# Head-output transpose of the first token chunk moved from TensorE to VectorE, with the decay-weight transpose given its own turn in the rotating PSUM banks

A Trainium2 kernel in raw Bass, reviewed for correctness before it was run.

## The reference

~~~python
import numpy as np
import jax
import jax.numpy as jnp
def _softmax(x, axis=-1):
    return jax.nn.softmax(x, axis=axis)
def _gelu(x):
    return jax.nn.gelu(x, approximate=True)
def _silu(x):
    return jax.nn.silu(x)
def _sigmoid(x):
    return jax.nn.sigmoid(x)
def _layernorm(x, axis=-1, eps=1e-05):
    m = jnp.mean(x, axis=axis, keepdims=True)
    v = jnp.var(x, axis=axis, keepdims=True)
    return (x - m) / jnp.sqrt(v + eps)
def _scatter_add(tgt, idx, src, axis=0):
    return tgt.at[idx].add(src)
def _segment_sum(src, seg, n):
    return jax.ops.segment_sum(src, seg, n)
kernel_name = 'mk_prb_d1_jaxref_r4_551a56'
def setup_inputs(seed: int=0):
    np.random.seed(seed)
    _w = jnp.asarray
    def _L0_attn_setup():
        import jax, jax.numpy as jnp
        import numpy as np
        EPS = 1e-06
        CAP = 15.0
        NH = 8
        def soft_cap(x, cap=CAP):
            return cap * jnp.tanh(x / cap)
        def _mlstm_scan(q, k, v, i_pre, f_pre):
            B, S, nh, DQ = q.shape
            DV = v.shape[-1]
            scale = DQ ** (-0.5)
            def step(carry, xs):
                C, n, m = carry
                q_t, k_t, v_t, i_t, f_t = xs
                f_log = jax.nn.log_sigmoid(f_t)
                m_new = jnp.maximum(f_log + m, i_t)
                F = jnp.exp(f_log + m - m_new)
                I = jnp.exp(i_t - m_new)
                C_new = F[..., None, None] * C + (I[..., None] * k_t)[..., :, None] * v_t[..., None, :]
                n_new = F[..., None] * n + I[..., None] * k_t
                qs = q_t * scale
                h_num = jnp.einsum('bhd,bhdv->bhv', qs, C_new)
                qn = jnp.einsum('bhd,bhd->bh', qs, n_new)
                denom = jnp.maximum(jnp.abs(qn), jnp.exp(-m_new)) + EPS
                h = h_num / denom[..., None]
                return ((C_new, n_new, m_new), h)
            C0 = jnp.zeros((B, nh, DQ, DV), q.dtype)
            n0 = jnp.zeros((B, nh, DQ), q.dtype)
            m0 = jnp.zeros((B, nh), q.dtype)
            to_s = lambda a: jnp.moveaxis(a, 1, 0)
            (Cf, nf, mf), hs = jax.lax.scan(step, (C0, n0, m0), (to_s(q), to_s(k), to_s(v), to_s(i_pre), to_s(f_pre)))
            return (jnp.moveaxis(hs, 0, 1), (Cf, nf, mf))
        def _multihead_norm(h, gamma):
            h32 = h.astype(jnp.float32)
            mu = jnp.mean(h32, axis=-1, keepdims=True)
            var = jnp.mean((h32 - mu) ** 2, axis=-1, keepdims=True)
            hn = (h32 - mu) * jax.lax.rsqrt(var + EPS)
            return (hn * gamma).astype(h.dtype)
        def _reference_tuple_inner(x, Wq, Wk, Wv, Wog, Wig, big, Wfg, bfg, gamma, Wout):
            B, S, D = x.shape
            q = x @ Wq.T
            k = x @ Wk.T
            v = x @ Wv.T
            o_preact = x @ Wog.T
            i_pre = soft_cap(x @ Wig.T + big)
            f_pre = soft_cap(x @ Wfg.T + bfg)
            q = q.reshape(B, S, NH, -1)
            k = k.reshape(B, S, NH, -1)
            v = v.reshape(B, S, NH, -1)
            h, state = _mlstm_scan(q, k, v, i_pre, f_pre)
            h_norm = _multihead_norm(h, gamma).reshape(B, S, -1)
            h_out = jax.nn.sigmoid(o_preact) * h_norm
            y = h_out @ Wout.T
            return (y, *state)
        key = jax.random.key(seed)
        ks = jax.random.split(key, 12)
        B, S, D = (2, 512, 512)
        QK, V = (D // 2, D)
        DHV = V // NH
        s = lambda fan_in: 1.0 / np.sqrt(fan_in)
        return {'x': jax.random.normal(ks[0], (B, S, D), jnp.float32), 'Wq': jax.random.normal(ks[1], (QK, D), jnp.float32) * s(D), 'Wk': jax.random.normal(ks[2], (QK, D), jnp.float32) * s(D), 'Wv': jax.random.normal(ks[3], (V, D), jnp.float32) * s(D), 'Wog': jax.random.normal(ks[4], (V, D), jnp.float32) * s(D), 'Wig': jax.random.normal(ks[5], (NH, D), jnp.float32) * s(D), 'big': jax.random.normal(ks[6], (NH,), jnp.float32) * 0.1, 'Wfg': jax.random.normal(ks[7], (NH, D), jnp.float32) * s(D), 'bfg': jax.random.normal(ks[8], (NH,), jnp.float32) * 0.1 + 3.0, 'gamma': jnp.ones((NH, DHV), jnp.float32), 'Wout': jax.random.normal(ks[9], (D, V), jnp.float32) * s(V)}
    _L0_attn_in = _L0_attn_setup()
    def _L0_ffn_setup():
        import jax, jax.numpy as jnp
        import numpy as np
        DIM_IN = 512
        DIM_HIDDEN = 2048
        key = jax.random.key(seed)
        k_x, k_g, k_u, k_d = jax.random.split(key, 4)
        s_in = 1.0 / np.sqrt(DIM_IN)
        s_hid = 1.0 / np.sqrt(DIM_HIDDEN)
        x = jax.random.normal(k_x, (4, 512, DIM_IN), dtype=jnp.float32)
        w_gate = jax.random.uniform(k_g, (DIM_HIDDEN, DIM_IN), jnp.float32, -s_in, s_in)
        w_up = jax.random.uniform(k_u, (DIM_HIDDEN, DIM_IN), jnp.float32, -s_in, s_in)
        w_down = jax.random.uniform(k_d, (DIM_IN, DIM_HIDDEN), jnp.float32, -s_hid, s_hid)
        return {'x': x, 'w_gate': w_gate, 'w_up': w_up, 'w_down': w_down}
    _L0_ffn_in = _L0_ffn_setup()
    _d = {'L0_attn_x': _L0_attn_in['x'], 'L0_attn_Wq': _L0_attn_in['Wq'], 'L0_attn_Wk': _L0_attn_in['Wk'], 'L0_attn_Wv': _L0_attn_in['Wv'], 'L0_attn_Wog': _L0_attn_in['Wog'], 'L0_attn_Wig': _L0_attn_in['Wig'], 'L0_attn_big': _L0_attn_in['big'], 'L0_attn_Wfg': _L0_attn_in['Wfg'], 'L0_attn_bfg': _L0_attn_in['bfg'], 'L0_attn_gamma': _L0_attn_in['gamma'], 'L0_attn_Wout': _L0_attn_in['Wout'], 'L0_ffn_w_gate': _L0_ffn_in['w_gate'], 'L0_ffn_w_up': _L0_ffn_in['w_up'], 'L0_ffn_w_down': _L0_ffn_in['w_down']}
    _x0 = _d['L0_attn_x']
    _d['L0_attn_x'] = jax.random.normal(jax.random.fold_in(jax.random.key(seed), 1), (8, 1024, 512), dtype=_x0.dtype)
    del _x0
    return _d
def reference(L0_attn_x, L0_attn_Wq, L0_attn_Wk, L0_attn_Wv, L0_attn_Wog, L0_attn_Wig, L0_attn_big, L0_attn_Wfg, L0_attn_bfg, L0_attn_gamma, L0_attn_Wout, L0_ffn_w_gate, L0_ffn_w_up, L0_ffn_w_down):
    def _L0_attn_ref(x, Wq, Wk, Wv, Wog, Wig, big, Wfg, bfg, gamma, Wout):
        import jax, jax.numpy as jnp
        import numpy as np
        EPS = 1e-06
        CAP = 15.0
        NH = 8
        def soft_cap(x, cap=CAP):
            return cap * jnp.tanh(x / cap)
        def _mlstm_scan(q, k, v, i_pre, f_pre):
            B, S, nh, DQ = q.shape
            DV = v.shape[-1]
            scale = DQ ** (-0.5)
            def step(carry, xs):
                C, n, m = carry
                q_t, k_t, v_t, i_t, f_t = xs
                f_log = jax.nn.log_sigmoid(f_t)
                m_new = jnp.maximum(f_log + m, i_t)
                F = jnp.exp(f_log + m - m_new)
                I = jnp.exp(i_t - m_new)
                C_new = F[..., None, None] * C + (I[..., None] * k_t)[..., :, None] * v_t[..., None, :]
                n_new = F[..., None] * n + I[..., None] * k_t
                qs = q_t * scale
                h_num = jnp.einsum('bhd,bhdv->bhv', qs, C_new)
                qn = jnp.einsum('bhd,bhd->bh', qs, n_new)
                denom = jnp.maximum(jnp.abs(qn), jnp.exp(-m_new)) + EPS
                h = h_num / denom[..., None]
                return ((C_new, n_new, m_new), h)
            C0 = jnp.zeros((B, nh, DQ, DV), q.dtype)
            n0 = jnp.zeros((B, nh, DQ), q.dtype)
            m0 = jnp.zeros((B, nh), q.dtype)
            to_s = lambda a: jnp.moveaxis(a, 1, 0)
            (Cf, nf, mf), hs = jax.lax.scan(step, (C0, n0, m0), (to_s(q), to_s(k), to_s(v), to_s(i_pre), to_s(f_pre)))
            return (jnp.moveaxis(hs, 0, 1), (Cf, nf, mf))
        def _multihead_norm(h, gamma):
            h32 = h.astype(jnp.float32)
            mu = jnp.mean(h32, axis=-1, keepdims=True)
            var = jnp.mean((h32 - mu) ** 2, axis=-1, keepdims=True)
            hn = (h32 - mu) * jax.lax.rsqrt(var + EPS)
            return (hn * gamma).astype(h.dtype)
        def _reference_tuple_inner(x, Wq, Wk, Wv, Wog, Wig, big, Wfg, bfg, gamma, Wout):
            B, S, D = x.shape
            q = x @ Wq.T
            k = x @ Wk.T
            v = x @ Wv.T
            o_preact = x @ Wog.T
            i_pre = soft_cap(x @ Wig.T + big)
            f_pre = soft_cap(x @ Wfg.T + bfg)
            q = q.reshape(B, S, NH, -1)
            k = k.reshape(B, S, NH, -1)
            v = v.reshape(B, S, NH, -1)
            h, state = _mlstm_scan(q, k, v, i_pre, f_pre)
            h_norm = _multihead_norm(h, gamma).reshape(B, S, -1)
            h_out = jax.nn.sigmoid(o_preact) * h_norm
            y = h_out @ Wout.T
            return (y, *state)
        return _reference_tuple_inner(x, Wq, Wk, Wv, Wog, Wig, big, Wfg, bfg, gamma, Wout)[0]
    def _L0_ffn_ref(x, w_gate, w_up, w_down):
        import jax, jax.numpy as jnp
        import numpy as np
        DIM_IN = 512
        DIM_HIDDEN = 2048
        gate = jnp.einsum('bsd,hd->bsh', x, w_gate)
        up = jnp.einsum('bsd,hd->bsh', x, w_up)
        gated = jax.nn.silu(gate) * up
        return jnp.einsum('bsh,dh->bsd', gated, w_down)
    x = L0_attn_x
    xn = _layernorm(x, axis=-1)
    x = x + _L0_attn_ref(xn, L0_attn_Wq, L0_attn_Wk, L0_attn_Wv, L0_attn_Wog, L0_attn_Wig, L0_attn_big, L0_attn_Wfg, L0_attn_bfg, L0_attn_gamma, L0_attn_Wout) + _L0_ffn_ref(xn, L0_ffn_w_gate, L0_ffn_w_up, L0_ffn_w_down)
    return x
_drawn_inputs = setup_inputs
def setup_inputs(seed=0):
    import zlib
    import numpy as np
    out = dict(_drawn_inputs(seed))
    spreads = {'L0_attn_gamma': (1.0, 0.2)}
    factors = {'L0_attn_big': 64.0}
    for name, (base, spread) in spreads.items():
        noise = np.random.default_rng([zlib.crc32(name.encode()), seed]).standard_normal(out[name].shape)
        drawn = base * np.exp(spread * noise) if base else spread * noise
        out[name] = jnp.asarray(drawn.astype(out[name].dtype))
    for name, factor in factors.items():
        out[name] = (out[name] * factor).astype(out[name].dtype)
    return out
~~~

## The kernel before

This version passed the check below.

Parts that the change does not touch are left out, as marked.

~~~python
from contextlib import ExitStack
import concourse.bass as bass
from concourse import mybir
ALU = mybir.AluOpType
ACT = mybir.ActivationFunctionType
AX = mybir.AxisListType
F32 = mybir.dt.float32
F32R = mybir.dt.float32r
F16 = mybir.dt.float16
BF16 = mybir.dt.bfloat16
I32 = mybir.dt.int32
R_MAX = bass.bass_isa.ReduceOp.max
P = 128
D = 512
KC = D // P
BATCH, SEQ = 8, 1024
BLOCK = 256
NCH = BLOCK // P
NB = BATCH * SEQ // BLOCK
PER_SEQ = SEQ // BLOCK
NH, DQ, DV = 8, 32, 64
NG = 2
HG = NH // NG
assert HG == KC
VW = DV + 2
GW = HG * VW
HID = 2048
NJ = HID // P
GR = 40
G_LOW = 64
NU = 2 * NH * DQ
XS = 2.0 ** 8
WS = 2.0 ** 14
HS = 2.0 ** -50
OS = 2.0 ** 10
QKS = 2.0 ** 5
CAP = 15.0
LN_EPS, EPS = 1e-5, 1e-6
USES = (["gates", "q", "k", "v0", "v1", "ffn0", "ffn1", "ffn2", "ffn3", "ffn4", "wbc", "kT", "ffn5", "o0",
         "ffn6", "st0", "ffn7", "ffn8", "st1", "ffn9", "ffn10", "st2", "ffn11", "hoT0", "ffn12", "st3", "o1",
         "ffn13", "att0", "ffn14", "ffn15", "hoT1", "att1"])
NUSE = len(USES)
assert NUSE % 3 == 0
def bank_no(name):
    return USES.index(name) % 3
def uses_told(b, before=NUSE):
    return len(USES[b:before:3])
AFTER = {j: [] for j in range(NJ)}
AFTER[0] = ["stack3"]
AFTER[2] = ["stats"]
AFTER[3] = ["wT"]
AFTER[4] = ["wbc", "kT", "es0"]
AFTER[5] = ["o0", "mean_var"]
AFTER[6] = ["es1", "pv0"]
AFTER[6] += ["xn0"]
AFTER[7] = ["turn00", "turn01"]
AFTER[8] = ["es2", "pv1", "center0", "turn02"]
AFTER[9] = ["scale0", "turn03", "xn1"]
AFTER[10] = ["heads0", "es3", "pv2"]
AFTER[11] = ["hoT0", "turn10"]
AFTER[12] = ["pv3", "o1", "center1"]
AFTER[13] = ["att0", "scale1", "turn11"]
AFTER[14] = ["heads1", "turn12", "turn13"]
AFTER[15] = ["hoT1", "xT0", "xT1"]
UNIT_IN = {j + 1: int(step[-1]) for j in AFTER for step in AFTER[j] if step.startswith("pv")}
WCOLS = {"gates": KC * GR, "qk": KC * NU, "v": KC * D, "o": KC * D, "g": KC * HID, "u": KC * HID, "out": KC * D,
         "d": NJ * D}
WNAMES = list(WCOLS)
PIECES = {n: 4 if c > 4096 else 1 for n, c in WCOLS.items()}
ROUNDS = [["gates", "qk", "v", "o"], ["g"], ["u"], ["out"], ["d"]]
SMALL_COLS = sum(WCOLS[n] for n in ROUNDS[0])
POOL_LOW = {"v": 1, "o": 1, "g": 3, "u": 2, "out": 1}
# ... lines 73 to 80 left out
NPIECES = sum(PIECES.values())
NS = len(WNAMES)
START = 1
TURNS = 16
DVE_OWN = 58
# ... lines 86 to 95 left out
def mlstm_mlp_kernel(nc, x, w_dram, gate_bias, gamma, out):
    ctx = ExitStack()
    with ctx:
        def sb(name, shape, dt):
            return ctx.enter_context(nc.sbuf_tensor(name, shape, dt))
        def pb(name):
            return ctx.enter_context(nc.psum_tensor(name, [P, 512], F32))
        def sem(name):
            return ctx.enter_context(nc.semaphore(name))
# ... lines 105 to 186 left out
        HB = 3
# ... lines 188 to 215 left out
        first_xt = sem("first_xt")
        x_loaded = sem("x_loaded")
        out_stored = sem("out_stored")
        res_copied = sem("res_copied")
        res_done = sem("res_done")
        work_full = sem("work_full")
        work_free = [sem(f"work_free{n}") for n in range(3)]
        stats_ready = sem("stats_ready")
        factors_ready = sem("factors_ready")
        xn_ready = sem("xn_ready")
        xn_turned = sem("xn_turned")
        xt_hi = sem("xt_hi")
        wT_full = sem("wT_full")
        wtok_ready = sem("wtok_ready")
        xt_ready = sem("xt_ready")
        gates_low = sem("gates_low")
        log_f_ready = sem("log_f_ready")
        rows_ready = sem("rows_ready")
        we_ready = sem("we_ready")
        parts_ready = sem("parts_ready")
        pair_ready = sem("pair_ready")
        e_full = sem("e_full")
        s_full = sem("s_full")
        exp_done = sem("exp_done")
        p_ready = sem("p_ready")
        qk_hi = sem("qk_hi")
# ... lines 242 to 271 left out
        def staged(name, k):
            if name == "gates":
                return stage[name].rearrange("p (k f) -> p k f", k=KC)
            return piece(name, stage[name], k)
        def bank(name):
            return work[bank_no(name)]
        def free_of(name):
            return work_free[bank_no(name)]
        def wait_bank(eng, i, name):
            n, b = USES.index(name), bank_no(name)
            eng.wait_ge(work_free[b], START + i * uses_told(b) + uses_told(b, n))
        def wait_full(eng, i, name):
            eng.wait_ge(work_full, i * NUSE + USES.index(name) + 1)
        def wait_drained(eng, i, name):
            b = bank_no(name)
            eng.wait_ge(work_free[b], START + i * uses_told(b) + uses_told(b, USES.index(name)) + 1)
        block = ctx.enter_context(nc.Block())
        x_blocks = x.rearrange("(i c p) d -> i p c d", c=NCH, p=P)
        out_blocks = out.rearrange("(i c p) d -> i p c d", c=NCH, p=P)
        @block.sync
        def _(sp):
# ... lines 293 to 308 left out
            with sp.Fori(0, NB) as i:
                sp.wait_ge(res_copied, NCH * (i + 1))
                sp.dma_start(xin, x_blocks[bass.ds((i + 1) % NB, 1), :, :, :]).then_inc(x_loaded, 16)
                sp.wait_ge(res_done, START + NCH * (i + 1))
                sp.dma_start(out_blocks[bass.ds(i, 1), :, :, :], res).then_inc(out_stored, 16)
            sp.wait_ge(x_loaded, 16 * (NB + 1))
            sp.wait_ge(out_stored, START + 16 * NB)
        @block.gpsimd
        def _(pool):
# ... lines 318 to 399 left out
            with pool.Fori(0, NB) as i:
# ... lines 401 to 408 left out
                for j in range(NJ):
                    pool.wait_ge(h_hi, i * NJ + j + 1)
                    g.tensor_tensor(hh[:, j % HB, 1, :], tt[:, j % 2, :], hh[:, j % HB, 0, :],
                                    ALU.subtract).then_inc(h_ready, 1)
                    for step in AFTER[j]:
                        if step.startswith("es"):
                            k = int(step[-1])
                            pool.wait_ge(exp_done, START + i * 4 + k + 1)
                            own.step(g.tensor_tensor(begun[0:1, 15:16], half_pow[0:1, 0:1], half_pow[0:1, 1:2],
                                                     ALU.add))
# ... lines 419 to 432 left out
        def _(act):
            s = nc.scalar
            def high_parts(r):
                act.wait_ge(w_scaled, r + 1)
                for name in ROUNDS[r]:
# ... lines 438 to 444 left out
                    for k in range(PIECES[name]):
                        w = staged(name, k)
                        if k >= dve_pieces(name):
                            s.activation(w, w, ACT.Copy, scale=scale).then_inc(w_in_place, 1)
                            act.wait_ge(w_in_place, pool_split_before(name, k - dve_pieces(name)) + 1)
                            s.activation(part(name, 0, k), w, ACT.Copy).then_inc(w_hi, 1)
                        else:
                            s.activation(part(name, 0, k), w, ACT.Copy, scale=scale).then_inc(w_hi, 1)
            def x_high(i, c, src):
                s.activation(xt[:, :, 0, c * P:(c + 1) * P], src.rearrange("p (k t) -> p k t", k=KC),
                             ACT.Copy).then_inc(xt_hi, 1)
            def norm_x(i, c):
                act.wait_ge(factors_ready, i + 1)
# ... lines 458 to 469 left out
            with act.Fori(0, NB) as i:
                own = Count(act_own, 2)
                wait_full(act, i, "gates")
                s.activation(lf[0:GR, :], bank("gates")[G_LOW:G_LOW + GR, 0:BLOCK], ACT.Copy).then_inc(gates_low, 1)
                wait_drained(act, i, "gates")
                own.step(s.activation(tg[0:GR, :], lf[0:GR, :], ACT.Tanh, bias=bias[:, 0:1],
                                      scale=unscale[0:GR, 0:1]))
# ... lines 477 to 481 left out
                s.activation(at["qs"], bank("q")[:, :], ACT.Copy,
                             scale=unscale[:, NS:NS + 1]).then_inc(free_of("q"), 1)
                wait_full(act, i, "k")
                s.activation(at["kf"], bank("k")[:, :], ACT.Copy,
                             scale=unscale[:, sc["qk"]:sc["qk"] + 1]).then_inc(free_of("k"), 1)
                wait_drained(act, i, "k")
                s.activation(qp[:, 0, :, :], qs, ACT.Copy, scale=unscale[:, NS + 2:NS + 3]).then_inc(qk_hi, 1)
                s.activation(kp[:, 0, :, :], kf, ACT.Copy, scale=unscale[:, NS + 2:NS + 3]).then_inc(qk_hi, 1)
                for c in range(NCH):
                    wait_full(act, i, f"v{c}")
                    s.activation(v[:, c, :, 0:DV], bank(f"v{c}")[:, :].rearrange("p (h e) -> p h e", h=NH), ACT.Copy,
                                 scale=unscale[:, sc["v"]:sc["v"] + 1]).then_inc(free_of(f"v{c}"), 1)
                act.wait_ge(out_stored, START + 16 * i)
                act.wait_ge(x_loaded, 16 * (i + 1))
                for c in range(NCH):
                    s.activation(res[:, c, :], xin[:, c, :], ACT.Copy).then_inc(res_copied, 1)
                for j in range(NJ):
                    wait_full(act, i, f"ffn{j}")
                    if j >= 2:
                        act.wait_ge(h_ready, i * NJ + j - 1)
                    s.activation(tt[:, j % 2, :], bank(f"ffn{j}")[:, 0:BLOCK], ACT.Tanh,
                                 scale=unscale[:, sc["g"]:sc["g"] + 1]).then_inc(tanh_done, 1)
                    wait_drained(act, i, f"ffn{j}")
                    s.activation(hh[:, j % HB, 0, :], tt[:, j % 2, :], ACT.Copy).then_inc(h_hi, 1)
                    if j == 2:
                        act.wait_ge(rows_ready, i + 1)
                        s.activation(we[0:72, :], wr[0:72, :], ACT.Exp).then_inc(we_ready, 1)
                    for step in AFTER[j]:
                        k = int(step[-1]) if step[-1].isdigit() else 0
                        if step == "wT":
                            act.wait_ge(wT_full, i + 1)
                            s.activation(at["wtok"], o_bank[:, GW:GW + NCH * 72], ACT.Copy).then_inc(wtok_ready, 1)
                        elif step.startswith("es"):
                            act.wait_ge(e_full, i * 4 + k + 1)
                            if k >= 2:
                                act.wait_ge(pv_full, i * 4 + k - 1)
                            s.activation(pm[:, k % 2, :], e_bank[:, :], ACT.Exp).then_inc(exp_done, 1)
                        elif step in ("o0", "o1"):
                            wait_full(act, i, step)
                            act.wait_ge(ho_ready, START + i * NCH + k)
                            s.activation(to, bank(step)[:, :], ACT.Tanh,
                                         scale=unscale[:, sc["o"]:sc["o"] + 1]).then_inc(free_of(step), 1)
                        elif step.startswith("pv"):
                            act.wait_ge(pv_full, i * 4 + k + 1)
                            act.wait_ge(ho_ready, START + i * NCH + k // 2)
                            s.activation(num[:, HG * (k % 2):HG * (k % 2) + HG, :],
                                         o_bank[:, 0:GW].rearrange("p (h e) -> p h e", h=HG),
                                         ACT.Copy).then_inc(num_ready, 1)
                        elif step.startswith("center"):
                            act.wait_ge(centered, i * NCH + k + 1)
                            s.activation(sq, num[:, :, 0:DV], ACT.Square).then_inc(squared, 1)
                        elif step.startswith("hoT"):
                            wait_full(act, i, step)
                            s.activation(ho[:, 0, :, :], bank(step)[:, :].rearrange("p (k t) -> p k t", k=KC),
                                         ACT.Copy).then_inc(ho_hi, 1)
                        elif step.startswith("xn"):
                            act.wait_ge(xn_turned, START + i * NCH * TURNS + k * TURNS)
                            norm_x(i + 1, k)
                        elif step.startswith("xT"):
                            act.wait_ge(xn_turned, START + i * NCH * TURNS + (k + 1) * TURNS)
                            s.activation(xt[:, :, 0, k * P:(k + 1) * P], xnt[:, k, :, :], ACT.Copy).then_inc(xt_hi, 1)
                own.close()
        @block.vector
        def _(dve):
# ... lines 546 to 582 left out
            def low_parts(r):
                for name in ROUNDS[r]:
                    if name in ("u", "d"):
                        dve.wait_ge(w_split, split_before(name))
                        dve.wait_ge(w_split_pool, pool_split_before("u" if name == "u" else "out"))
                    for k in range(dve_pieces(name)):
                        dve.wait_ge(w_hi, pieces_before(name, k) + 1)
                        d.scalar_tensor_tensor(out=part(name, 1, k), in0=staged(name, k),
                                               scalar=wscale[:, sc[name]:sc[name] + 1], in1=part(name, 0, k),
                                               op0=ALU.mult, op1=ALU.subtract).then_inc(w_split, 1)
            def stats(step):
                for c in range(NCH):
                    step(d.bn_stats(bn6[:, c, :], xin[:, c, :]))
            def means():
                for c in range(NCH):
                    d.bn_aggr(mean_var[:, c, :], bn6[:, c, :]).then_inc(stats_ready, 1)
            def x_low(i, c, src):
                dve.wait_ge(xt_hi, NCH * i + c + 1)
                d.tensor_tensor(xt[:, :, 1, c * P:(c + 1) * P], src, xt[:, :, 0, c * P:(c + 1) * P],
                                ALU.subtract).then_inc(xt_ready, 1)
            maxima(0)
            scales(0)
# ... lines 605 to 642 left out
            d.tensor_scalar(unscale[:, NS + 1:NS + 2], unscale[:, NS + 1:NS + 2], 2.0 ** 5 / WS, None,
                            ALU.mult).then_inc(w_unscaled, 1)
            low_parts(3)
            low_parts(4)
            def add_mlstm(i, c):
                wait_full(dve, i, f"att{c}")
                dve.wait_ge(res_copied, i * NCH + c + 1)
                d.scalar_tensor_tensor(out=res[:, c, :], in0=bank(f"att{c}")[:, :],
                                       scalar=unscale[:, sc["out"]:sc["out"] + 1], in1=res[:, c, :],
                                       op0=ALU.mult, op1=ALU.add).then_inc(free_of(f"att{c}"), 1)
            with dve.Fori(0, NB) as i:
                own = Count(dve_own, DVE_OWN)
                def stack(h):
                    rows = slice(h * DQ, (h + 1) * DQ)
                    for n, (q_part, k_part) in enumerate(((0, 0), (1, 0), (0, 1))):
                        to_ = slice((h + n) % HG * DQ, ((h + n) % HG + 1) * DQ)
                        d.tensor_copy(qq[to_, :, h, :], qp[rows, q_part, :, :]).then_inc(stacks_ready, 1)
                        d.tensor_copy(kk[to_, :, h, :], kp[rows, k_part, :, :]).then_inc(stacks_ready, 1)
                dve.wait_ge(gates_low, i + 1)
                d.tensor_tensor(lf[0:GR, :], bank("gates")[0:GR, 0:BLOCK], lf[0:GR, :],
                                ALU.add).then_inc(free_of("gates"), 1)
                dve.wait_ge(log_f_ready, i + 1)
                own.step(d.tensor_scalar(lf[0:NH, :], lf[0:NH, :], -1.0, None, ALU.mult))
                own.step(d.tensor_scalar(ip[0:NH, :], tg[0:NH, :], CAP, None, ALU.mult))
                own.settle(dve, i)
# ... lines 668 to 688 left out
                d.tensor_tensor(pair_l[96:96 + NH, :], aa[0:NH, :], a_hi[0:NH, :].bitcast(F32),
                                ALU.subtract).then_inc(parts_ready, 1)
                dve.wait_ge(qk_hi, 2 * (i + 1))
                own.step(d.scalar_tensor_tensor(out=qp[:, 1, :, :], in0=qs, scalar=unscale[:, NS + 2:NS + 3],
# ... lines 693 to 699 left out
                for j in range(NJ):
# ... lines 701 to 705 left out
                    d.scalar_tensor_tensor(out=tt[:, j % 2, :], in0=tt[:, j % 2, :], scalar=HS,
                                           in1=b[:, BLOCK:2 * BLOCK], op0=ALU.mult,
                                           op1=ALU.mult).then_inc(free_of(f"ffn{j}"), 1)
                    for step in AFTER[j]:
                        k_ = int(step[-1]) if step[-1].isdigit() else 0
# ... lines 711 to 715 left out
                        elif step == "wT":
# ... lines 717 to 719 left out
                            d.tensor_tensor(we_r[32:32 + NH, :], we[0:NH, :], we_r[0:NH, :].bitcast(F32),
                                            ALU.subtract).then_inc(we_split, 1)
                        elif step == "mean_var":
                            means()
                        elif step == "wbc":
                            wb = bank("wbc")[:, :].rearrange("p (g t) -> p g t", g=NG)
                            wait_full(dve, i, "wbc")
                            wait_drained(dve, i, "q")
                            d.tensor_tensor(at["qi"], at["qs"], bank("wbc")[:, :], ALU.mult).then_inc(qi_ready, 1)
                            d.tensor_copy(decay, wb[:, :, P - 1:BLOCK:P]).then_inc(free_of("wbc"), 1)
                        elif step == "kT":
                            wait_full(dve, i, "kT")
                            dve.wait_ge(wtok_ready, i + 1)
                            d.tensor_tensor(kt[:, :, :].rearrange("p c (h e) -> p c h e", h=NH),
                                            bank("kT")[:, :].rearrange("p (c h e) -> p c h e", c=NCH, h=NH),
                                            wtok[:, :, 32:32 + NH].unsqueeze(3).broadcast_to((P, NCH, NH, DQ)),
                                            ALU.mult).then_inc(free_of("kT"), 1)
                        elif step.startswith("es"):
                            dve.wait_ge(s_full, i * 4 + k_ + 1)
                            dve.wait_ge(masked, i * 4 + k_ + 1)
                            d.scalar_tensor_tensor(out=pm[:, k_ % 2, :], in0=s_bank[:, :],
                                                   scalar=unscale[:, NS + 3:NS + 4], in1=pm[:, k_ % 2, :],
                                                   op0=ALU.mult, op1=ALU.mult).then_inc(p_ready, 1)
                        elif step.startswith("pv"):
                            c, g = k_ // 2, k_ % 2
                            wait_full(dve, i, f"st{k_}")
                            wait_drained(dve, i, "wbc")
                            d.tensor_tensor(upd, own_head[:, :], bank(f"st{k_}")[:, 0:GW],
                                            ALU.mult).then_inc(free_of(f"st{k_}"), 1)
                            wait_drained(dve, i, f"st{k_}")
                            d.scalar_tensor_tensor(out=state[:, g, :], in0=state[:, g, :],
                                                   scalar=decay[:, g, c:c + 1], in1=upd, op0=ALU.mult,
                                                   op1=ALU.add).then_inc(state_ready, 1)
                            if k_ == 3:
                                dve.wait_ge(state_ready, START + i * 5 + 4)
                                d.tensor_scalar(at["state"], at["state"], keep[:, bass.ds(i + 1, 1)], None,
                                                ALU.mult).then_inc(state_ready, 1)
                        elif step.startswith("center"):
                            dve.wait_ge(num_ready, START + i * 4 + 2 * k_ + 2)
                            own.step(d.tensor_reduce(hsum, num[:, :, 0:DV], AX.X, ALU.add))
                            own.settle(dve, i)
                            own.step(d.tensor_scalar(mu, hsum, 1.0 / DV, None, ALU.mult))
                            own.settle(dve, i)
                            d.tensor_tensor(num[:, :, 0:DV], num[:, :, 0:DV],
                                            mu.unsqueeze(2).broadcast_to((P, NH, DV)),
                                            ALU.subtract).then_inc(centered, 1)
                            own.step(d.scalar_tensor_tensor(out=den, in0=num[:, :, DV], scalar=-1.0,
                                                            in1=wtok[:, k_, 64:64 + NH], op0=ALU.mult, op1=ALU.max))
# ... lines 768 to 773 left out
                        elif step.startswith("scale"):
                            dve.wait_ge(squared, i * NCH + k_ + 1)
                            own.step(d.tensor_reduce(vsum, sq, AX.X, ALU.add))
                            own.settle(dve, i)
# ... lines 778 to 782 left out
                        elif step.startswith("heads"):
                            dve.wait_ge(rd_ready, i * NCH + k_ + 1)
                            own.step(d.scalar_tensor_tensor(out=fac, in0=rden, scalar=OS, in1=rd, op0=ALU.mult,
                                                            op1=ALU.mult))
                            own.settle(dve, i)
                            own.step(d.tensor_tensor(num[:, :, 0:DV], num[:, :, 0:DV],
                                                     fac.unsqueeze(2).broadcast_to((P, NH, DV)), ALU.mult))
                            own.settle(dve, i)
                            wait_drained(dve, i, f"o{k_}")
                            d.scalar_tensor_tensor(out=hof.rearrange("p (h e) -> p h e", h=NH),
                                                   in0=to.rearrange("p (h e) -> p h e", h=NH), scalar=1.0,
                                                   in1=num[:, :, 0:DV], op0=ALU.add,
                                                   op1=ALU.mult).then_inc(ho_ready, 1)
                        elif step.startswith("hoT"):
                            dve.wait_ge(ho_hi, i * NCH + k_ + 1)
                            d.tensor_tensor(ho[:, 1, :, :], bank(step)[:, :].rearrange("p (k t) -> p k t", k=KC),
                                            ho[:, 0, :, :], ALU.subtract).then_inc(free_of(step), 1)
                        elif step.startswith("turn"):
                            c = int(step[-2])
                            dve.wait_ge(xn_ready, NCH * (i + 1) + c + 1)
                            tokens = slice(k_ * 32, (k_ + 1) * 32)
                            for r in range(P // 32):
                                features = xn[tokens, :].rearrange("t (k r f) -> t r k f", k=KC, f=32)[:, r, :, :]
                                d.transpose(xnt[r * 32:(r + 1) * 32, c, :, tokens], features).then_inc(xn_turned, 1)
                        elif step.startswith("xT"):
                            x_low(i + 1, k_, xnt[:, k_, :, :])
                        elif step == "att0":
                            add_mlstm(i, 0)
                for c in range(NCH):
                    if c == 1:
                        add_mlstm(i, 1)
                    dve.wait_ge(acc_full, i * NCH + c + 1)
                    wait_drained(dve, i, f"att{c}")
                    d.scalar_tensor_tensor(out=res[:, c, :], in0=acc[c][:, :], scalar=unscale[:, NS + 1:NS + 2],
                                           in1=res[:, c, :], op0=ALU.mult, op1=ALU.add).then_inc(res_done, 1)
                own.close()
        @block.tensor
        def _(pe):
            t = nc.tensor
            def three(dst, w, a, first, last):
                t.matmul(dst, w[0], a[0], start=first, stop=False, skip_group_check=True)
                t.matmul(dst, w[0], a[1], start=False, stop=False, skip_group_check=True)
                return t.matmul(dst, w[1], a[0], start=False, stop=last, skip_group_check=True)
            def by_feature(dst, w, f0, f1):
                for k in range(KC):
                    mm_ = three(dst, (w[:, 0, k, f0:f1], w[:, 1, k, f0:f1]), (xt[:, k, 0, :], xt[:, k, 1, :]),
                                k == 0, k == KC - 1)
                return mm_
            def by_token(dst, c, w):
                span = slice(c * P, (c + 1) * P)
                for k in range(KC):
                    mm_ = three(dst, (xt[:, k, 0, span], xt[:, k, 1, span]), (w[:, 0, k, :], w[:, 1, k, :]),
                                k == 0, k == KC - 1)
                return mm_
            pe.wait_ge(consts, 1)
            for c in range(NCH):
                pe.wait_ge(xn_ready, c + 1)
                for k in range(KC):
                    tr = t.transpose((e_bank, s_bank)[c][:, k * P:(k + 1) * P], xn[:, k * P:(k + 1) * P],
                                     ident[:, :])
                tr.then_inc(first_xt, 1)
            with pe.Fori(0, NB) as i:
                def down(j):
                    pe.wait_ge(h_ready, i * NJ + j + 1)
                    for c in range(NCH):
                        if j == 0:
                            pe.wait_ge(res_done, START + i * NCH)
                        span = slice(c * P, (c + 1) * P)
                        h = hh[:, j % HB, :, :]
                        mm_ = three(acc[c][:, :], (h[:, 0, span], h[:, 1, span]), (w_d[:, 0, j, :], w_d[:, 1, j, :]),
                                    j == 0, j == NJ - 1)
                        if j == NJ - 1:
                            mm_.then_inc(acc_full, 1)
                def project(c):
                    wait_drained(pe, i, f"hoT{c}")
                    for n in range(KC):
                        mm_ = three(bank(f"att{c}")[:, :], (ho[:, 0, n, :], ho[:, 1, n, :]),
                                    (w_out[:, 0, n, :], w_out[:, 1, n, :]), n == 0, n == KC - 1)
                    mm_.then_inc(work_full, 1)
                pe.wait_ge(xt_ready, NCH * (i + 1))
                wait_bank(pe, i, "gates")
                for k in range(KC):
                    t.matmul(bank("gates")[0:G_LOW + GR, 0:BLOCK], w_gates[:, k, :], xt[:, k, 0, :], start=(k == 0),
                             stop=(k == KC - 1), skip_group_check=True)
                    mm_ = t.matmul(bank("gates")[0:GR, 0:BLOCK], w_gates[:, k, 0:GR], xt[:, k, 1, :], start=False,
                                   stop=(k == KC - 1), skip_group_check=True)
                mm_.then_inc(work_full, 1)
                for name, f in (("q", 0), ("k", NH * DQ)):
                    wait_bank(pe, i, name)
                    for g in range(NG):
                        mm_ = by_feature(bank(name)[:, g * BLOCK:(g + 1) * BLOCK], w_qk, f + g * P, f + (g + 1) * P)
                    mm_.then_inc(work_full, 1)
                for c in range(NCH):
                    wait_bank(pe, i, f"v{c}")
                    by_token(bank(f"v{c}")[:, :], c, w_v).then_inc(work_full, 1)
                for j in range(NJ):
                    name = f"ffn{j}"
                    wait_bank(pe, i, name)
                    if j in UNIT_IN:
                        pe.wait_ge(p_ready, START + i * 4 + UNIT_IN[j] + 1)
                    for k in range(KC):
                        if j in UNIT_IN:
# ... lines 885 to 890 left out
                        three(bank(name)[:, 0:BLOCK], (w_g[:, 0, k, j * P:(j + 1) * P], w_g[:, 1, k, j * P:(j + 1) * P]),
                              (xt[:, k, 0, :], xt[:, k, 1, :]), k == 0, k == KC - 1)
                    by_feature(bank(name)[:, BLOCK:2 * BLOCK], w_u, j * P, (j + 1) * P).then_inc(work_full, 1)
                    if j >= 2:
                        down(j - 2)
                    for step in AFTER[j]:
                        k = int(step[-1]) if step[-1].isdigit() else 0
                        if step in USES:
                            wait_bank(pe, i, step)
                        if step == "wT":
                            pe.wait_ge(we_ready, i + 1)
                            for c in range(NCH):
                                tr = t.transpose(o_bank[:, GW + c * 72:GW + (c + 1) * 72],
                                                 we[0:72, c * P:(c + 1) * P], ident[0:72, 0:72])
                            tr.then_inc(wT_full, 1)
                        elif step == "wbc":
                            pe.wait_ge(we_split, i + 1)
                            for g in range(NG):
                                mm_ = t.matmul(bank(step)[:, g * BLOCK:(g + 1) * BLOCK], spread[0:GR, g, :],
                                               we_r[:, :], start=True, stop=True)
                            mm_.then_inc(work_full, 1)
                        elif step == "kT":
                            wait_drained(pe, i, "k")
                            for c in range(NCH):
                                for g in range(NG):
                                    n = c * NG + g
                                    tr = t.transpose(bank(step)[:, n * P:(n + 1) * P], kf[:, g, c * P:(c + 1) * P],
                                                     ident[:, :])
                            tr.then_inc(work_full, 1)
                        elif step.startswith("es"):
                            c, g = k // 2, k % 2
                            span = slice(c * P, (c + 1) * P)
                            pe.wait_ge(pair_ready, i * NCH + c + 1)
                            pe.wait_ge(exp_done, START + i * 4 + k)
                            t.matmul(e_bank[:, :], pair_l[:, span], pair_r[:, g * HG:(g + 1) * HG, :], start=True,
                                     stop=True).then_inc(e_full, 1)
                            pe.wait_ge(stacks_ready, (i + 1) * 6 * HG)
                            pe.wait_ge(p_ready, START + i * 4 + k)
                            for h in range(HG):
                                mm_ = t.matmul(s_bank[:, h * P:(h + 1) * P], kk[:, g, h, span], qq[:, g, h, span],
                                               start=True, stop=True)
                            mm_.then_inc(s_full, 1)
                        elif step in ("o0", "o1"):
                            by_token(bank(step)[:, :], k, w_o).then_inc(work_full, 1)
                        elif step.startswith("pv"):
                            c, g = k // 2, k % 2
                            span = slice(c * P, (c + 1) * P)
                            pe.wait_ge(qi_ready, i + 1)
                            pe.wait_ge(state_ready, START + i * 5 + (k - 1 if c else 0))
                            pe.wait_ge(num_ready, START + i * 4 + k)
                            t.matmul(o_bank[:, 0:GW], qi[:, g, span], state[:, g, :], start=True, stop=False,
                                     skip_group_check=True)
                            wait_drained(pe, i, f"v{c}")
                            wait_bank(pe, i, f"st{k}")
                            wait_drained(pe, i, "kT")
                            t.matmul(bank(f"st{k}")[:, 0:GW], kt[:, c, g * P:(g + 1) * P],
                                     v[:, c, g * HG:(g + 1) * HG, :], start=True,
                                     stop=True).then_inc(work_full, 1)
                        elif step.startswith("hoT"):
                            pe.wait_ge(ho_ready, START + i * NCH + k + 1)
                            for n in range(KC):
                                tr = t.transpose(bank(step)[:, n * P:(n + 1) * P], hof[:, n * P:(n + 1) * P],
                                                 ident[:, :])
                            tr.then_inc(work_full, 1)
                        elif step == "att0":
                            project(0)
                down(NJ - 2)
                down(NJ - 1)
                wait_bank(pe, i, "att1")
                project(1)
def kernel(L0_attn_x, L0_attn_Wq, L0_attn_Wk, L0_attn_Wv, L0_attn_Wog, L0_attn_Wig, L0_attn_big, L0_attn_Wfg,
# ... lines 962 to 982 left out
    ap = {n: nc.dram_tensor(f"{n}_dram", a.shape, F32, kind="ExternalInput").ap() for n, a in arrays.items()}
    out = nc.dram_tensor("out_dram", (BATCH * SEQ, D), F32, kind="ExternalOutput").ap()
# ... lines 985 to 988 left out
~~~

## The change

The change takes the transposes of chunk 0's normalised head output off TensorE. VectorE now turns `hof` in 32x32 blocks into `xnt[:, 1]`, which is idle until the next block's second chunk is turned. ScalarE and VectorE then split the result into `ho` high and low parts from SBUF. The bank turn that `hoT0` gives up goes to `wT`, so the decay-weight transposes leave the tail of `o_bank` and use the common full/free protocol in place of `wT_full` and `wtok_ready`.

~~~diff
--- before.py
+++ after.py
@@ -35,10 +35,10 @@
 OS = 2.0 ** 10
 QKS = 2.0 ** 5
 CAP = 15.0
 LN_EPS, EPS = 1e-5, 1e-6
-USES = (["gates", "q", "k", "v0", "v1", "ffn0", "ffn1", "ffn2", "ffn3", "ffn4", "wbc", "kT", "ffn5", "o0",
-         "ffn6", "st0", "ffn7", "ffn8", "st1", "ffn9", "ffn10", "st2", "ffn11", "hoT0", "ffn12", "st3", "o1",
+USES = (["gates", "q", "k", "v0", "v1", "ffn0", "ffn1", "ffn2", "ffn3", "wT", "ffn4", "wbc", "kT", "ffn5", "o0",
+         "ffn6", "st0", "ffn7", "ffn8", "st1", "ffn9", "ffn10", "st2", "ffn11", "ffn12", "st3", "o1",
          "ffn13", "att0", "ffn14", "ffn15", "hoT1", "att1"])
 NUSE = len(USES)
 assert NUSE % 3 == 0
 def bank_no(name):
@@ -55,10 +55,10 @@
 AFTER[6] += ["xn0"]
 AFTER[7] = ["turn00", "turn01"]
 AFTER[8] = ["es2", "pv1", "center0", "turn02"]
 AFTER[9] = ["scale0", "turn03", "xn1"]
-AFTER[10] = ["heads0", "es3", "pv2"]
-AFTER[11] = ["hoT0", "turn10"]
+AFTER[10] = ["heads0", "es3", "pv2", "hoTurn0", "hoTurn1"]
+AFTER[11] = ["hoTurn2", "hoTurn3", "hoT0", "turn10"]
 AFTER[12] = ["pv3", "o1", "center1"]
 AFTER[13] = ["att0", "scale1", "turn11"]
 AFTER[14] = ["heads1", "turn12", "turn13"]
 AFTER[15] = ["hoT1", "xT0", "xT1"]
@@ -224,10 +224,10 @@
         factors_ready = sem("factors_ready")
         xn_ready = sem("xn_ready")
         xn_turned = sem("xn_turned")
         xt_hi = sem("xt_hi")
-        wT_full = sem("wT_full")
-        wtok_ready = sem("wtok_ready")
+        ho_turned = sem("ho_turned")
+        ho_split = sem("ho_split")
         xt_ready = sem("xt_ready")
         gates_low = sem("gates_low")
         log_f_ready = sem("log_f_ready")
         rows_ready = sem("rows_ready")
@@ -508,10 +508,10 @@
                         s.activation(we[0:72, :], wr[0:72, :], ACT.Exp).then_inc(we_ready, 1)
                     for step in AFTER[j]:
                         k = int(step[-1]) if step[-1].isdigit() else 0
                         if step == "wT":
-                            act.wait_ge(wT_full, i + 1)
-                            s.activation(at["wtok"], o_bank[:, GW:GW + NCH * 72], ACT.Copy).then_inc(wtok_ready, 1)
+                            wait_full(act, i, "wT")
+                            s.activation(at["wtok"], bank("wT")[:, 0:NCH * 72], ACT.Copy).then_inc(free_of("wT"), 1)
                         elif step.startswith("es"):
                             act.wait_ge(e_full, i * 4 + k + 1)
                             if k >= 2:
                                 act.wait_ge(pv_full, i * 4 + k - 1)
@@ -529,9 +529,12 @@
                                          ACT.Copy).then_inc(num_ready, 1)
                         elif step.startswith("center"):
                             act.wait_ge(centered, i * NCH + k + 1)
                             s.activation(sq, num[:, :, 0:DV], ACT.Square).then_inc(squared, 1)
-                        elif step.startswith("hoT"):
+                        elif step == "hoT0":
+                            act.wait_ge(ho_turned, (i + 1) * TURNS)
+                            s.activation(ho[:, 0, :, :], xnt[:, 1, :, :], ACT.Copy).then_inc(ho_hi, 1)
+                        elif step == "hoT1":
                             wait_full(act, i, step)
                             s.activation(ho[:, 0, :, :], bank(step)[:, :].rearrange("p (k t) -> p k t", k=KC),
                                          ACT.Copy).then_inc(ho_hi, 1)
                         elif step.startswith("xn"):
@@ -651,8 +654,13 @@
                                        scalar=unscale[:, sc["out"]:sc["out"] + 1], in1=res[:, c, :],
                                        op0=ALU.mult, op1=ALU.add).then_inc(free_of(f"att{c}"), 1)
             with dve.Fori(0, NB) as i:
                 own = Count(dve_own, DVE_OWN)
+                def turn(dst, src, q, turned):
+                    tokens = slice(q * 32, (q + 1) * 32)
+                    for r in range(P // 32):
+                        features = src[tokens, :].rearrange("t (k r f) -> t r k f", k=KC, f=32)[:, r, :, :]
+                        d.transpose(dst[r * 32:(r + 1) * 32, :, tokens], features).then_inc(turned, 1)
                 def stack(h):
                     rows = slice(h * DQ, (h + 1) * DQ)
                     for n, (q_part, k_part) in enumerate(((0, 0), (1, 0), (0, 1))):
                         to_ = slice((h + n) % HG * DQ, ((h + n) % HG + 1) * DQ)
@@ -728,9 +736,9 @@
                             d.tensor_tensor(at["qi"], at["qs"], bank("wbc")[:, :], ALU.mult).then_inc(qi_ready, 1)
                             d.tensor_copy(decay, wb[:, :, P - 1:BLOCK:P]).then_inc(free_of("wbc"), 1)
                         elif step == "kT":
                             wait_full(dve, i, "kT")
-                            dve.wait_ge(wtok_ready, i + 1)
+                            wait_drained(dve, i, "wT")
                             d.tensor_tensor(kt[:, :, :].rearrange("p c (h e) -> p c h e", h=NH),
                                             bank("kT")[:, :].rearrange("p (c h e) -> p c h e", c=NCH, h=NH),
                                             wtok[:, :, 32:32 + NH].unsqueeze(3).broadcast_to((P, NCH, NH, DQ)),
                                             ALU.mult).then_inc(free_of("kT"), 1)
@@ -792,19 +800,24 @@
                             d.scalar_tensor_tensor(out=hof.rearrange("p (h e) -> p h e", h=NH),
                                                    in0=to.rearrange("p (h e) -> p h e", h=NH), scalar=1.0,
                                                    in1=num[:, :, 0:DV], op0=ALU.add,
                                                    op1=ALU.mult).then_inc(ho_ready, 1)
-                        elif step.startswith("hoT"):
+                        elif step.startswith("hoTurn"):
+                            if k_ == 0:
+                                dve.wait_ge(ho_ready, START + i * NCH + 1)
+                            turn(xnt[:, 1, :, :], hof, k_, ho_turned)
+                        elif step == "hoT0":
+                            dve.wait_ge(ho_hi, i * NCH + 1)
+                            d.tensor_tensor(ho[:, 1, :, :], xnt[:, 1, :, :], ho[:, 0, :, :],
+                                            ALU.subtract).then_inc(ho_split, 1)
+                        elif step == "hoT1":
                             dve.wait_ge(ho_hi, i * NCH + k_ + 1)
                             d.tensor_tensor(ho[:, 1, :, :], bank(step)[:, :].rearrange("p (k t) -> p k t", k=KC),
                                             ho[:, 0, :, :], ALU.subtract).then_inc(free_of(step), 1)
                         elif step.startswith("turn"):
                             c = int(step[-2])
                             dve.wait_ge(xn_ready, NCH * (i + 1) + c + 1)
-                            tokens = slice(k_ * 32, (k_ + 1) * 32)
-                            for r in range(P // 32):
-                                features = xn[tokens, :].rearrange("t (k r f) -> t r k f", k=KC, f=32)[:, r, :, :]
-                                d.transpose(xnt[r * 32:(r + 1) * 32, c, :, tokens], features).then_inc(xn_turned, 1)
+                            turn(xnt[:, c, :, :], xn, k_, xn_turned)
                         elif step.startswith("xT"):
                             x_low(i + 1, k_, xnt[:, k_, :, :])
                         elif step == "att0":
                             add_mlstm(i, 0)
@@ -853,9 +866,12 @@
                                     j == 0, j == NJ - 1)
                         if j == NJ - 1:
                             mm_.then_inc(acc_full, 1)
                 def project(c):
-                    wait_drained(pe, i, f"hoT{c}")
+                    if c == 0:
+                        pe.wait_ge(ho_split, i + 1)
+                    else:
+                        wait_drained(pe, i, "hoT1")
                     for n in range(KC):
                         mm_ = three(bank(f"att{c}")[:, :], (ho[:, 0, n, :], ho[:, 1, n, :]),
                                     (w_out[:, 0, n, :], w_out[:, 1, n, :]), n == 0, n == KC - 1)
                     mm_.then_inc(work_full, 1)
@@ -899,11 +915,11 @@
                             wait_bank(pe, i, step)
                         if step == "wT":
                             pe.wait_ge(we_ready, i + 1)
                             for c in range(NCH):
-                                tr = t.transpose(o_bank[:, GW + c * 72:GW + (c + 1) * 72],
-                                                 we[0:72, c * P:(c + 1) * P], ident[0:72, 0:72])
-                            tr.then_inc(wT_full, 1)
+                                tr = t.transpose(bank(step)[:, c * 72:(c + 1) * 72], we[0:72, c * P:(c + 1) * P],
+                                                 ident[0:72, 0:72])
+                            tr.then_inc(work_full, 1)
                         elif step == "wbc":
                             pe.wait_ge(we_split, i + 1)
                             for g in range(NG):
                                 mm_ = t.matmul(bank(step)[:, g * BLOCK:(g + 1) * BLOCK], spread[0:GR, g, :],
@@ -945,9 +961,9 @@
                             wait_drained(pe, i, "kT")
                             t.matmul(bank(f"st{k}")[:, 0:GW], kt[:, c, g * P:(g + 1) * P],
                                      v[:, c, g * HG:(g + 1) * HG, :], start=True,
                                      stop=True).then_inc(work_full, 1)
-                        elif step.startswith("hoT"):
+                        elif step == "hoT1":
                             pe.wait_ge(ho_ready, START + i * NCH + k + 1)
                             for n in range(KC):
                                 tr = t.transpose(bank(step)[:, n * P:(n + 1) * P], hof[:, n * P:(n + 1) * P],
                                                  ident[:, :])
~~~

## The check

The check is the build for the chip, then a run in the instruction-level simulator with its race detector on. The run must end, and the outputs must be finite and agree with the reference within bounds. The ways it can end:

A. it passes
B. a data race: two accesses to the same memory (SBUF, PSUM or DRAM) that nothing orders, a PSUM bank conflict among them
C. a semaphore race: a wait that different increments can meet, or an increment or clear that is not ordered with a wait and can change what the wait sees
D. deadlock or hang: instructions wait on each other for ever, whether the build finds the cycle, the simulator stops, or the run times out
E. NaN or inf turns up in an output or on the way
F. wrong values: finite, but they differ from the reference by more than the check allows
G. a read of memory that was never written or still holds another tile's data, or an access out of bounds
H. the build refuses the kernel: no space, an operand or instruction that the hardware rules do not allow, or a check of the builder such as low-precision accumulation
I. the chip stops the program with an error

## The review, before the run

**Bank rotation.** `USES` loses `hoT0` and gains `wT` at index 9, so it still has 33 entries, 11 per bank. Bank 0 is now gates, v0, ffn1, wT, kT, ffn6, ffn8, ffn10, ffn12, ffn13, ffn15. Bank 1 is q, v1, ffn2, ffn4, ffn5, st0, st1, st2, st3, att0, hoT1. Bank 2 is k, ffn0, ffn3, wbc, o0, ffn7, ffn9, ffn11, o1, ffn14, att1.

TensorE's order (ffn3, wT, ffn4, wbc, kT, …, ffn11, ffn12, st3, o1) matches the list, so `work_full` counts stay aligned. Each use has one `work_full` increment and one free. `wT` is freed by ScalarE's `then_inc(free_of("wT"), 1)`, and no `hoT0` free remains. Mixed ScalarE and VectorE increments on one `work_free` are serialised, because TensorE starts the next use only after the previous free.

**Deadlock.** `kT` waits for `wT` drained, which ScalarE does at j=3. `ffn6` waits for `kT`, freed by VectorE at j=4. `o0` waits for `wbc`. `st3` waits for `st2`, and `o1` now waits for `ffn11`, freed at VectorE's j=11. All of these precede the waiter.

At j=11 VectorE gates ffn11, finishes the turns, then waits on `ho_hi`. ScalarE reaches `hoT0` after pv2, whose `pv_full` comes from TensorE inside ffn11. That needs `p_ready` from VectorE's es2 at j=8. No cycle is found.

**`ho_turned`, `ho_split`.** Each `hoTurn` issues four transposes, so four of them give 16 = `TURNS` per trip, matching `act.wait_ge(ho_turned, (i + 1) * TURNS)`. `ho_split` gains one per trip against `i + 1`. `ho_hi` still gains two per trip.

**`xnt[:, 1]`.** Its last readers in the previous trip are ScalarE's `xT1` and VectorE's `x_low`. `x_low` waits on `xt_hi`, so ScalarE's read is done before VectorE reuses the buffer. ScalarE's `hoT0` read follows `ho_turned`. VectorE's subtract follows `ho_hi`, which also covers its own earlier transposes. `turn10` then overwrites the buffer, and ScalarE's read is already ordered by that same `ho_hi` wait.

The least trusted place is the subtract that reads `xnt[:, 1, :, :]`, followed directly by `turn10`'s transposes writing it. No semaphore orders the two. It is write-after-read on one in-order engine. The Trainium skill's VectorE page says the next operation does not start until the pipe empties, and its stale-data warning is for read-after-write. The order should hold, unless the detector demands a wait for this too.

**`hof`.** `hoTurn0` waits `ho_ready >= START + i * NCH + 1`, the completion of heads0. heads1 rewrites `hof` only after VectorE's `hoT0`, whose `ho_hi` wait implies that all 16 reads are done.

**`ho`.** TensorE's hoT0 transposes used to order ScalarE's write behind the previous trip's `project(1)`. Now the chain runs through VectorE: `add_mlstm(i, 1)` waited `wait_full` of att1 before the next trip's turns. For hoT1, ScalarE waits on TensorE transposes issued after `project(0)`, which waited on `ho_split`.

**`wtok`, `o_bank`.** `kT` waits `wait_drained(dve, i, "wT")`. Earlier readers of `wtok` precede this trip's gates drain. The `o_bank` tail has no remaining reader in the shown code.

**Layout and numerics.** `turn` gives `dst[p, k, t] = src[t, k*128 + p]`, the layout of the former TensorE transpose. All partitions and tokens are covered before either read. `hof` and `xn` are both transposed with the same `ident` into F32 banks elsewhere, so matching dtypes are likely. The hi/lo split is unchanged.

**Dispatch.** `hoTurn*` is tested before `hoT0`, and does not start with `turn`. It matches no shown branch on ScalarE, TensorE or GpSimd. `own` counts are unaffected. A stale semaphore name or an alias of `xnt` in omitted code is a small residual risk.

Chances: A 0.76, B 0.12, C 0.02, D 0.02, E 0.01, F 0.03, G 0.01, H 0.02, I 0.01.

Forecast: A

## The result

The version failed with a data race.

~~~text
RaceCondition: Single-core race (core 0)
WRITE(arena) without proper synchronization with prior op READ(arena) which is DVE instruction #207, but this WRITE is only synchronized with DVE instructions through #206.
Prior Instruction I-1245 : DVE TensorTensor wait:S[ho_hi]>=R[DVE_tmp_1161] out=[dt.float16@arena_set+14448:[[32688, 128], [1, 512]]] in=[dt.float32@arena_set+11464:[[16344, 128], [1, 512]], dt.float16@arena_set+13936:[[32688, 128], [1, 512]]] op=AluOpType.subtract  update:S[ho_split]++1
Current Instruction I-1249 : DVE StreamTranspose wait:S[xn_ready]>=R[DVE_tmp_1246] out=[dt.float32@arena_set+11464:[[16344, 32], [128, 4], [1, 32]]] in=[dt.float32@arena_set+10440:[[16344, 32], [128, 4], [1, 32]]]  update:S[xn_turned]++1
~~~

## The repair

A later version passed the same check. Against the failing version:

~~~diff
--- before.py
+++ after.py
@@ -51,20 +51,20 @@
 AFTER[3] = ["wT"]
 AFTER[4] = ["wbc", "kT", "es0"]
 AFTER[5] = ["o0", "mean_var"]
 AFTER[6] = ["es1", "pv0"]
 AFTER[6] += ["xn0"]
 AFTER[7] = ["turn00", "turn01"]
 AFTER[8] = ["es2", "pv1", "center0", "turn02"]
 AFTER[9] = ["scale0", "turn03", "xn1"]
 AFTER[10] = ["heads0", "es3", "pv2", "hoTurn0", "hoTurn1"]
-AFTER[11] = ["hoTurn2", "hoTurn3", "hoT0", "turn10"]
-AFTER[12] = ["pv3", "o1", "center1"]
+AFTER[11] = ["hoTurn2", "hoTurn3", "hoT0"]
+AFTER[12] = ["pv3", "o1", "center1", "turn10"]
 AFTER[13] = ["att0", "scale1", "turn11"]
 AFTER[14] = ["heads1", "turn12", "turn13"]
 AFTER[15] = ["hoT1", "xT0", "xT1"]
 UNIT_IN = {j + 1: int(step[-1]) for j in AFTER for step in AFTER[j] if step.startswith("pv")}
 WCOLS = {"gates": KC * GR, "qk": KC * NU, "v": KC * D, "o": KC * D, "g": KC * HID, "u": KC * HID, "out": KC * D,
          "d": NJ * D}
 WNAMES = list(WCOLS)
 PIECES = {n: 4 if c > 4096 else 1 for n, c in WCOLS.items()}
 ROUNDS = [["gates", "qk", "v", "o"], ["g"], ["u"], ["out"], ["d"]]
@@ -810,18 +810,20 @@
                             d.tensor_tensor(ho[:, 1, :, :], xnt[:, 1, :, :], ho[:, 0, :, :],
                                             ALU.subtract).then_inc(ho_split, 1)
                         elif step == "hoT1":
                             dve.wait_ge(ho_hi, i * NCH + k_ + 1)
                             d.tensor_tensor(ho[:, 1, :, :], bank(step)[:, :].rearrange("p (k t) -> p k t", k=KC),
                                             ho[:, 0, :, :], ALU.subtract).then_inc(free_of(step), 1)
                         elif step.startswith("turn"):
                             c = int(step[-2])
                             dve.wait_ge(xn_ready, NCH * (i + 1) + c + 1)
+                            if (c, k_) == (1, 0):
+                                dve.wait_ge(ho_split, i + 1)
                             turn(xnt[:, c, :, :], xn, k_, xn_turned)
                         elif step.startswith("xT"):
                             x_low(i + 1, k_, xnt[:, k_, :, :])
                         elif step == "att0":
                             add_mlstm(i, 0)
                 for c in range(NCH):
                     if c == 1:
                         add_mlstm(i, 1)
                     dve.wait_ge(acc_full, i * NCH + c + 1)
~~~

## Which parts matter

Each of these was run through the same check:

- only the part of the repair at lines 60 to 61 (from `AFTER[11] = ["hoTurn2", "hoTurn3", "hoT0", "turn10"]`) of the failing version: passed the check
- only the part of the repair at lines 819 to 819 (from `turn(xnt[:, c, :, :], xn, k_, xn_turned)`) of the failing version: passed the check

## Why

The fault is a write-after-read on VectorE with no semaphore between the two accesses. The failing version sets `AFTER[11] = ["hoTurn2", "hoTurn3", "hoT0", "turn10"]`, so VectorE runs these steps in this order:

1. `hoTurn2` and `hoTurn3` transpose into `xnt[:, 1]`, each incrementing `ho_turned`.
2. `hoT0` waits `dve.wait_ge(ho_hi, i * NCH + 1)`, subtracts with `xnt[:, 1, :, :]` as first input, and increments `ho_split`.
3. `turn10` waits `dve.wait_ge(xn_ready, NCH * (i + 1) + c + 1)` and transposes `xn` back into `xnt[:, 1]`.

The tool's two instructions are steps 2 and 3. I-1245 waits on `ho_hi`, updates `ho_split`, and reads from offset 11464. I-1249 waits on `xn_ready`, updates `xn_turned`, and writes from the same offset, 32 partitions deep. That is the first of the four transposes of `turn10`, with `q` and `r` both 0.

The numbers in the message fit the semaphore chain. The four `hoTurn` steps make 16 increments of `ho_turned` per trip. ScalarE waits for `(i + 1) * TURNS`, copies, and increments `ho_hi`. VectorE's wait on `ho_hi` therefore proves its own transposes complete, up to the last one of `hoTurn3`. That transpose stands directly before the subtract, which agrees with "through #206" against #207.

Nothing after that covers the subtract. The `xn_ready` increment appears to come from ScalarE's `xn1` step at j=9 (most of `norm_x` is left out), which precedes ScalarE's `hoT0` at j=11, so it cannot depend on the subtract. `ho_split` does record the subtract's completion, but in the failing version only TensorE waits on it, in `project(0)`. The detector does not accept program order on one engine as ordering here.

Before the change, `hoT0` on VectorE read a PSUM bank, so nothing in this stretch read `xnt[:, 1]` just ahead of `turn10`. The new use of `xnt[:, 1]` as scratch created the hazard.

The repair has two parts, and each alone passed the check, so either is enough for this check.

- **The wait.** `dve.wait_ge(ho_split, i + 1)` before the first `turn1` transpose names the missing edge. `ho_split` gains one per trip, from the subtract itself. Guarding only `(c, k_) == (1, 0)` suffices, because the later transposes follow that wait.
- **The move.** With `turn10` after `pv3`, `o1` and `center1` in `AFTER[12]`, VectorE first passes `wait_drained(dve, i, f"st{k_}")` in `pv3`. That waits on the free increment of a VectorE instruction later than the subtract, and the detector evidently counts earlier VectorE instructions as covered. `center1` adds `own.settle` calls. Which of these waits the detector credits was not run.

The wait orders the write by the subtract's own completion. The move orders it by the completion of a later VectorE instruction, which covers the subtract only if VectorE finishes its instructions in order, as the detector's "through #206" takes it to. The wait is the sturdier one, since the move depends on waits placed there for other reasons. The evidence does not show the speed of either.

## On a chip

This is not settled by anything shown: the Trainium skill's VectorE page measures stale data for a same-engine read after a write, and gives no measurement for a write by one instruction after a read by an earlier one. By that page's model the transpose is not held, since its input and output start in the same quadrant as the subtract's, so it may start before the subtract ends; whether its writes could overtake the remaining reads is not shown.

## The review in hindsight

The review found the exact pair. It called it the least trusted place and wrote "No semaphore orders the two." It then forecast A, with B at 0.12.

The step that went wrong was "It is write-after-read on one in-order engine" followed by "The order should hold, unless the detector demands a wait for this too." Program order was taken as ordering, and the one open condition was never closed by a line of code.

The support drawn from the VectorE page was partial. The same page says that an instruction which is not held starts earlier, and that the drain is no data-visibility fence.

Elsewhere the review counted by completion: it argued that the `ho_hi` wait covers all 16 transposes. The same count applied to the subtract stops one short, because the subtract comes after that wait. Its own increment, `ho_split`, has no waiter on VectorE before `turn10`, and the `xn_ready` increment appears to come from ScalarE's j=9. Apart from the body of `norm_x`, which is left out, that could be read from the kernel and the diff before any run.

## What to carry to other kernels

When an idle buffer is borrowed as scratch, list its last reader in the new use and its first writer in the old use, and find the wait that joins them, even if both run on one engine. Count which instruction each wait proves complete: a wait met before an instruction issues says nothing about that instruction. Here the detector reported a same-engine write-after-read without such a wait. A wait on the reader's own increment cleared the report, and so did moving the writer behind waits on later instructions of the same engine.
